# # Unrolling the pipelined item loops by two rounds, in the shared drivers

A Trainium2 kernel in raw Bass, reviewed for correctness before it was run.

## The reference

~~~python
import numpy as np
import jax
import jax.numpy as jnp
def _softmax(x, axis=-1):
    return jax.nn.softmax(x, axis=axis)
def _gelu(x):
    return jax.nn.gelu(x, approximate=True)
def _silu(x):
    return jax.nn.silu(x)
def _sigmoid(x):
    return jax.nn.sigmoid(x)
def _layernorm(x, axis=-1, eps=1e-05):
    m = jnp.mean(x, axis=axis, keepdims=True)
    v = jnp.var(x, axis=axis, keepdims=True)
    return (x - m) / jnp.sqrt(v + eps)
def _scatter_add(tgt, idx, src, axis=0):
    return tgt.at[idx].add(src)
def _segment_sum(src, seg, n):
    return jax.ops.segment_sum(src, seg, n)
kernel_name = 'mk_gnn_resnorm_d2_gnn_r8_c98f08'
def setup_inputs(seed: int=0):
    np.random.seed(seed)
    _w = jnp.asarray
    def _rec_inputs():
        import jax
        import jax.numpy as jnp
        _gk = jax.random.key(seed)
        x = -0.0003713 + 1 * jax.random.normal(jax.random.fold_in(_gk, 1), (6250, 128), jnp.float32)
        _s = jax.random.randint(jax.random.fold_in(_gk, 2), (100000,), 0, 6250, jnp.int32)
        _d = jax.random.randint(jax.random.fold_in(_gk, 3), (100000,), 0, 6250, jnp.int32)
        _loop = jnp.arange(6250, dtype=jnp.int32)
        src = jnp.concatenate([_s, _d, _loop])
        dst = jnp.concatenate([_d, _s, _loop])
        _o = jnp.argsort(dst, stable=True)
        src = src[_o]
        dst = dst[_o]
        edge_attr_32 = 0.000135552 + 1.00015 * jax.random.normal(jax.random.fold_in(_gk, 12), (206250, 32), jnp.float32)
        edge_attr_32_n2 = 0.000135552 + 1.00015 * jax.random.normal(jax.random.fold_in(_gk, 13), (206250, 32), jnp.float32)
        return (x, src, dst, edge_attr_32, edge_attr_32_n2)
    x, src, dst, edge_attr_32, edge_attr_32_n2 = _rec_inputs()
    def _L0_gnn_setup():
        import jax, jax.numpy as jnp
        import numpy as np
        N_NODES = 12500
        N_EDGES = 200000
        D = 128
        NEG_SLOPE = 0.2
        key = jax.random.key(seed)
        k1, k2, k3, k4, k5, k6 = jax.random.split(key, 6)
        x = jax.random.normal(k1, (N_NODES, D), dtype=jnp.float32)
        src = jax.random.randint(k2, (N_EDGES,), 0, N_NODES)
        dst = jax.random.randint(k3, (N_EDGES,), 0, N_NODES)
        W = jax.random.uniform(k4, (D, D), dtype=jnp.float32, minval=-1.0, maxval=1.0) / np.sqrt(D)
        a_left = jax.random.uniform(k5, (1, D), dtype=jnp.float32, minval=-1.0, maxval=1.0) / np.sqrt(D)
        a_right = jax.random.uniform(k6, (1, D), dtype=jnp.float32, minval=-1.0, maxval=1.0) / np.sqrt(D)
        return {'x': x, 'src': src, 'dst': dst, 'W': W, 'a_left': a_left, 'a_right': a_right}
    _L0_gnn_all = _L0_gnn_setup()
    _L0_gnn_in = {k: v for k, v in _L0_gnn_all.items() if k in ('W', 'a_left', 'a_right')}
    del _L0_gnn_all
    def _L1_gnn_setup():
        import jax, jax.numpy as jnp
        import numpy as np
        N_NODES = 12500
        N_EDGES = 200000
        NODE_DIM = 128
        EDGE_DIM = 32
        OUT_DIM = 128
        key = jax.random.key(seed)
        ks = jax.random.split(key, 8)
        x = jax.random.normal(ks[0], (N_NODES, NODE_DIM), dtype=jnp.float32)
        edge_index = jax.random.randint(ks[1], (2, N_EDGES), 0, N_NODES, dtype=jnp.int64)
        edge_attr = jax.random.normal(ks[2], (N_EDGES, EDGE_DIM), dtype=jnp.float32)
        edge_t = jax.random.normal(ks[3], (N_EDGES, EDGE_DIM), dtype=jnp.float32)
        in_m = NODE_DIM + 2 * EDGE_DIM
        Wm = jax.random.uniform(ks[4], (in_m, OUT_DIM), minval=-1.0, maxval=1.0) / np.sqrt(in_m)
        bm = jax.random.uniform(ks[5], (OUT_DIM,), minval=-1.0, maxval=1.0) / np.sqrt(in_m)
        Wr = jax.random.uniform(ks[6], (NODE_DIM, OUT_DIM), minval=-1.0, maxval=1.0) / np.sqrt(NODE_DIM)
        br = jax.random.uniform(ks[7], (OUT_DIM,), minval=-1.0, maxval=1.0) / np.sqrt(NODE_DIM)
        return {'x': x, 'edge_index': edge_index, 'edge_attr': edge_attr, 'edge_t': edge_t, 'Wm': Wm, 'bm': bm, 'Wr': Wr, 'br': br}
    _L1_gnn_all = _L1_gnn_setup()
    _L1_gnn_in = {k: v for k, v in _L1_gnn_all.items() if k in ('Wm', 'bm', 'Wr', 'br')}
    del _L1_gnn_all
    return {'x': x, 'src': src, 'dst': dst, 'edge_attr_32': edge_attr_32, 'edge_attr_32_n2': edge_attr_32_n2, 'L0_gnn_W': _L0_gnn_in['W'], 'L0_gnn_a_left': _L0_gnn_in['a_left'], 'L0_gnn_a_right': _L0_gnn_in['a_right'], 'L1_gnn_Wm': _L1_gnn_in['Wm'], 'L1_gnn_bm': _L1_gnn_in['bm'], 'L1_gnn_Wr': _L1_gnn_in['Wr'], 'L1_gnn_br': _L1_gnn_in['br']}
def reference(x, src, dst, edge_attr_32, edge_attr_32_n2, L0_gnn_W, L0_gnn_a_left, L0_gnn_a_right, L1_gnn_Wm, L1_gnn_bm, L1_gnn_Wr, L1_gnn_br):
    import jax
    import jax.numpy as jnp
    def _L0_gnn_ref(x, src, dst, W, a_left, a_right):
        import jax, jax.numpy as jnp
        import numpy as np
        N_NODES = 12500
        N_EDGES = 200000
        D = 128
        NEG_SLOPE = 0.2
        n = x.shape[0]
        h = x @ W.T
        e_l = h @ a_left.T
        e_r = h @ a_right.T
        e = e_l[src] + e_r[dst]
        e = jnp.where(e >= 0, e, NEG_SLOPE * e)
        e = e[:, 0]
        m = jax.ops.segment_max(e, dst, num_segments=n)
        m = jnp.where(jnp.isfinite(m), m, 0.0)
        ex = jnp.exp(e - m[dst])
        denom = jax.ops.segment_sum(ex, dst, num_segments=n)
        alpha = ex / jnp.maximum(denom[dst], 1e-38)
        msg = h[src] * alpha[:, None]
        out = jax.ops.segment_sum(msg, dst, num_segments=n)
        return out
    def _L1_gnn_ref(x, edge_index, edge_attr, edge_t, Wm, bm, Wr, br):
        import jax, jax.numpy as jnp
        import numpy as np
        N_NODES = 12500
        N_EDGES = 200000
        NODE_DIM = 128
        EDGE_DIM = 32
        OUT_DIM = 128
        row, col = (edge_index[0], edge_index[1])
        msg = jnp.concatenate([x[col], edge_attr, edge_t], axis=1)
        agg = jax.ops.segment_sum(msg, row, num_segments=x.shape[0])
        out = agg @ Wm + bm
        out = 0.5 * out + (x @ Wr + br)
        return out
    edge_index = jnp.stack([src, dst])
    x = _layernorm(x + _L0_gnn_ref(x, src, dst, L0_gnn_W, L0_gnn_a_left, L0_gnn_a_right), axis=-1)
    x = _layernorm(x + _L1_gnn_ref(x, edge_index, edge_attr_32, edge_attr_32_n2, L1_gnn_Wm, L1_gnn_bm, L1_gnn_Wr, L1_gnn_br), axis=-1)
    return x
_drawn_inputs = setup_inputs
def setup_inputs(seed=0):
    import zlib
    import numpy as np
    out = dict(_drawn_inputs(seed))
    spreads = {}
    factors = {'L0_gnn_a_right': 5.495, 'L1_gnn_bm': 4.885}
    for name, (base, spread) in spreads.items():
        noise = np.random.default_rng([zlib.crc32(name.encode()), seed]).standard_normal(out[name].shape)
        drawn = base * np.exp(spread * noise) if base else spread * noise
        out[name] = jnp.asarray(drawn.astype(out[name].dtype))
    for name, factor in factors.items():
        out[name] = (out[name] * factor).astype(out[name].dtype)
    return out
~~~

## The kernel before

This version passed the check below.

Parts that the change does not touch are left out, as marked.

~~~python
import concourse.bass as bass
from concourse import mybir
from contextlib import ExitStack
N = 6250
D = 128
E = 206250
FE = 64
P = 128
NB = (N + P - 1) // P
NBP = NB + 1
NP = NBP * P
PAD_NODE = NB * P
CH = 4
IT = CH * P
IT_BITS = IT.bit_length() - 1
EC = -(-(E + IT) // (P * 16)) * 16
EP = EC * P
SLOTS = 6
DEPTH = 3
K = -(-(E // IT + NB - DEPTH) // SLOTS) * SLOTS + DEPTH
KC = K + 2 * SLOTS
TW = D + 3
SW = D + 2
RW = D + 1
PARTS = 3
LAST = N - (NB - 1) * P
EARLY = 2
NG = 7
HG = 3
SKIP = float(1 << 22)
SLOPE = 0.2
EPS = 1e-5
LEAST = -1e30
MOST = 1e38
DST, SRC = 0, 1
assert K >= E // IT + NB and EP - IT >= E and K % SLOTS == DEPTH and KC <= 512 and IT == 1 << IT_BITS
f32, bf16, i32 = mybir.dt.float32, mybir.dt.bfloat16, mybir.dt.int32
ALU, ACT, AX = mybir.AluOpType, mybir.ActivationFunctionType, mybir.AxisListType
class Shared:
    pass
def at_least(eng, s, n):
    if not isinstance(n, int) or n > 0:
        eng.wait_ge(s, n)
def after(i, c, each):
    return i * each + each * (c // SLOTS + 1)
LOOPS = (K - DEPTH) // SLOTS
def skewed(eng, step):
    for c in range(DEPTH):
        step(0, c)
    with eng.Fori(0, LOOPS) as i:
        for c in range(DEPTH, DEPTH + SLOTS):
            step(i, c)
    for c in range(DEPTH, 2 * DEPTH):
        step(LOOPS, c)
def ahead(eng, work):
    for c in range(SLOTS):
        work(0, c)
    with eng.Fori(0, LOOPS - 1) as i:
        for c in range(SLOTS, 2 * SLOTS):
            work(i, c)
    for c in range(SLOTS, SLOTS + DEPTH):
        work(LOOPS - 1, c)
def item(i, c):
    return not isinstance(i, int) or 0 <= i * SLOTS + c < K
def setup_stage(nc, g, xn, xt, w, wt, a2, wm, wr, bm, br, src_h, dst_h):
    with ExitStack() as ctx:
        def sb(name, shape, dt=f32):
            return ctx.enter_context(nc.sbuf_tensor(name, shape, dt))
        def sem(name):
            return ctx.enter_context(nc.semaphore(name))
        HW = D + 2
        xts = sb("xt_sb", [P, NBP, P])
        w_sb = sb("w0_sb", [P, D])
        a_sb = sb("a_sb", [P, 2])
        wx = sb("wx", [P, HW])
        ids = sb("ids", [P, 2, EC], i32)
        hii = sb("hii", [P, 2, EC], i32)
        his = sb("his", [P, 2, EC], bf16)
        here = sb("here", [P, 2, EC], bf16)
        er_rest = sb("er_rest", [P, 2, NBP])
        elp = sb("elp", [P, NBP, 2])
        c128 = sb("c128", [P, P])
        cnt = sb("cnt", [P, 2, NBP])
        tot = sb("tot", [P, 2, NBP])
        run = sb("run", [P, 2, NBP])
        toti = sb("toti", [P, 2, NBP], i32)
        nit = sb("nit", [P, 2, NBP])
        itend = sb("itend", [P, 2, NBP])
        dlt = sb("dlt", [P, 2, NBP])
        junk = sb("junk", [P, NBP])
        col = sb("col", [P, 4])
        past = sb("past", [P, 2, KC])
        e0f = sb("e0f", [1, 2, KC])
        has = sb("has", [1, KC])
        low = sb("low", [P, 4])
        padrec = sb("padrec", [P, CH, RW])
        ps = [ctx.enter_context(nc.psum_tensor(f"ps_s{i}", [P, 512], f32)) for i in range(8)]
        s_ld, s_edge, s_tab, s_pad = (sem(f"su_{n}") for n in ("load", "edges", "table_stored", "pad_stored"))
        s_const, s_id, s_wx, s_wxc, s_h, s_hc, s_one, s_fix = (
            sem(f"su_{n}") for n in ("const", "ident", "wx", "wx_copied", "h", "h_copied", "one", "table_made"))
        s_low, s_lowt, s_lowm, s_lowb = (sem(f"su_{n}") for n in ("low", "low_turned", "low_least", "low_spread"))
        s_cnt, s_tot, s_col, s_it, s_itc, s_chain, s_padv = (
            sem(f"su_{n}") for n in ("counted", "totals", "columns", "items", "items_copied", "chain", "pad_made"))
        block = ctx.enter_context(nc.Block())
        groups = -(-NBP // HG)
        @block.sync
        def _(sp):
            sp.dma_start(ids[:, 0, :], dst_h.rearrange("(p c) -> p c", p=P)).then_inc(s_edge, 16)
            for to, of in ((w_sb[:, :], w), (wx[:, 0:D], wt), (a_sb[:, :], a2),
                           (xts[:, :, :], xt.rearrange("p (b n) -> p b n", n=P)),
                           (g.x[:, :, :], xn.rearrange("(b p) d -> p b d", p=P)),
                           (g.wmr[:, 0:D], wm[0:D, :]), (g.wm2[:, :], wm[D:D + FE, :]), (g.wmr[:, D:2 * D], wr),
                           (g.brow[:, 0, :], bm), (g.brow[:, 1, :], br)):
                sp.dma_start(to, of).then_inc(s_ld, 16)
            sp.dma_start(ids[:, 1, :], src_h.rearrange("(p c) -> p c", p=P)).then_inc(s_edge, 16)
            sp.wait_ge(s_fix, 1)
            sp.dma_start(g.table_d.rearrange("(b p) w -> p b w", p=P), g.table[:, :, :]).then_inc(s_tab, 16)
            sp.wait_ge(s_padv, 2)
            sp.dma_start(g.rec_d[E:E + IT, :].rearrange("(p j) w -> p j w", p=P), padrec[:, :, :]).then_inc(s_pad, 16)
            sp.wait_ge(s_tab, 16)
            sp.wait_ge(s_pad, 16)
            sp.wait_ge(s_ld, 160)
        @block.gpsimd
        def _(pool):
            pool.iota(g.iota[:, :], pattern=[[1, 512]], base=0, channel_multiplier=0, allow_small_or_imprecise_dtypes=True).then_inc(s_const, 1)
            pool.memset(g.ones[:, :], 1.0).then_inc(s_const, 1)
            pool.memset(g.onesb[:, :], 1.0).then_inc(s_const, 1)
            pool.iota(g.part[:, :], pattern=[[0, 1]], base=0, channel_multiplier=1, allow_small_or_imprecise_dtypes=True).then_inc(s_const, 1)
            pool.memset(c128[:, :], float(P)).then_inc(s_const, 1)
            pool.memset(cnt[:, :, NB:NBP], 0.0).then_inc(s_const, 1)
            pool.memset(g.ident[:, :], 0.0).then_inc(s_id, 1)
            pool.memset(g.tri[:, :], 0.0).then_inc(s_id, 1)
            pool.wait_ge(s_id, 2)
            pool.affine_select(out=g.ident[:, :], in_=g.ident[:, :], compare_op=ALU.not_equal, fill=1.0,
                               base=0, pattern=[[-1, P]], channel_multiplier=1).then_inc(s_id, 1)
            pool.affine_select(out=g.tri[:, :], in_=g.tri[:, :], compare_op=ALU.is_ge, fill=1.0,
                               base=0, pattern=[[-1, P]], channel_multiplier=1).then_inc(s_id, 1)
            pool.memset(padrec[:, :, 0:RW - 1], 0.0).then_inc(s_padv, 1)
            pool.memset(padrec[:, :, RW - 1:RW], float(PAD_NODE)).then_inc(s_padv, 1)
            pool.memset(g.acc[:, :, :], 0.0).then_inc(s_const, 1)
            pool.memset(g.erm[:, :, 1:2], LEAST).then_inc(s_const, 1)
            pool.memset(g.erm_parts[:, :, :, 1], 0.0).then_inc(s_const, 1)
            pool.wait_ge(s_id, 3)
            pool.tensor_copy(g.identb[:, :], g.ident[:, :]).then_inc(s_const, 1)
            pool.wait_ge(s_const, 1)
            pool.tensor_copy(g.iotab[:, :], g.iota[:, 0:P]).then_inc(s_const, 1)
        @block.scalar
        def _(act):
            act.wait_ge(s_wx, 1)
            nc.scalar.activation(wx[:, D:HW], ps[7][:, 0:2], ACT.Copy).then_inc(s_wxc, 1)
            for i in range(groups):
                nb = min(HG, NBP - HG * i)
                act.wait_ge(s_h, i + 1)
                nc.scalar.activation(g.table[:, HG * i:HG * i + nb, 0:HW],
                                     ps[i % 4][:, 0:nb * HW].rearrange("p (b w) -> p b w", w=HW), ACT.Copy).then_inc(s_hc, 1)
        @block.tensor
        def _(pe):
            pe.wait_ge(s_ld, 160)
            nc.tensor.matmul(ps[7][:, 0:2], w_sb[:, :], a_sb[:, :], start=True, stop=True).then_inc(s_wx, 1)
            pe.wait_ge(s_wxc, 1)
            for i in range(groups):
                at_least(pe, s_hc, i - 3)
                for n in range(min(HG, NBP - HG * i)):
                    h = nc.tensor.matmul(ps[i % 4][:, n * HW:(n + 1) * HW], xts[:, HG * i + n, :], wx[:, :], start=True, stop=True)
                h.then_inc(s_h, 1)
            pe.wait_ge(s_low, 1)
            pe.wait_ge(s_id, 4)
            pe.wait_ge(s_const, 3)
            nc.tensor.matmul(ps[6][0:1, 0:P], low[:, 0:1], g.ident[:, :], start=True, stop=True).then_inc(s_lowt, 1)
            pe.wait_ge(s_lowm, 1)
            nc.tensor.matmul(ps[6][:, P:P + 1], g.ones[0:1, :], low[0:1, 1:2], start=True, stop=True).then_inc(s_lowb, 1)
            pe.wait_ge(s_cnt, 1)
            nc.tensor.matmul(ps[4][:, 0:2 * NBP], g.ones[:, :], cnt[:, :, :].rearrange("p a b -> p (a b)"), start=True, stop=True).then_inc(s_tot, 1)
            for a in range(2):
                pe.wait_ge(s_col, 1)
                at_least(pe, s_itc, a)
                nc.tensor.matmul(ps[0][:, 0:KC], c128[0:NB, :], past[0:NB, a, :], start=True, stop=True)
                nc.tensor.matmul(ps[1][0:1, 0:KC], col[0:NB, 2 * a + 1:2 * a + 2], past[0:NB, a, :], start=True, stop=True).then_inc(s_it, 1)
        @block.vector
        def _(dve):
            chain = [0]
            def link(ins):
                chain[0] += 1
                ins.then_inc(s_chain, 1)
                dve.wait_ge(s_chain, chain[0])
            dve.wait_ge(s_hc, groups)
            nc.vector.tensor_reduce(low[:, 0:1], g.table[:, :, D], axis=AX.X, op=ALU.min).then_inc(s_low, 1)
            link(nc.vector.tensor_copy(g.erm[:, :, 0], g.table[:, :, D + 1]))
            nc.vector.memset(g.table[:, :, D + 1:SW], 1.0).then_inc(s_one, 1)
            dve.wait_ge(s_lowt, 1)
            nc.vector.tensor_reduce(low[0:1, 1:2], ps[6][0:1, 0:P], axis=AX.X, op=ALU.min).then_inc(s_lowm, 1)
            dve.wait_ge(s_edge, 16)
            link(nc.vector.tensor_scalar(hii[:, 0, :], ids[:, 0, :], 7, None, ALU.arith_shift_right))
            link(nc.vector.tensor_copy(his[:, 0, :], hii[:, 0, :]))
            dve.wait_ge(s_lowb, 1)
            link(nc.vector.tensor_copy(g.elmin[:, :], ps[6][:, P:P + 1]))
            link(nc.vector.tensor_scalar(g.ermin[:, :, :], g.erm[:, :, 0:1], g.elmin[:, 0:1], None, ALU.add))
            for h in range(PARTS):
                link(nc.vector.tensor_copy(g.erm_parts[:, :, h, 0], (g.erm[:, :, 0], er_rest[:, 0, :], er_rest[:, 1, :])[h]))
                if h + 1 < PARTS:
                    link(nc.vector.tensor_tensor(er_rest[:, h, :], (g.erm[:, :, 0], er_rest[:, 0, :])[h], g.erm_parts[:, :, h, 0], ALU.subtract))
            link(nc.vector.tensor_scalar(elp[:, :, 0], g.table[:, :, D], g.elmin[:, 0:1], None, ALU.subtract))
            parts = g.table[:, :, SW:TW].bitcast(bf16)
            link(nc.vector.tensor_copy(parts[:, :, 0], elp[:, :, 0]))
            link(nc.vector.tensor_tensor(elp[:, :, 1], elp[:, :, 0], parts[:, :, 0], ALU.subtract))
            dve.wait_ge(s_one, 1)
            nc.vector.tensor_copy(parts[:, :, 1], elp[:, :, 1]).then_inc(s_fix, 1)
            dve.wait_ge(s_edge, 32)
            link(nc.vector.tensor_scalar(hii[:, 1, :], ids[:, 1, :], 7, None, ALU.arith_shift_right))
            link(nc.vector.tensor_copy(his[:, 1, :], hii[:, 1, :]))
            dve.wait_ge(s_const, 11)
            with dve.Fori(0, NB) as b:
                for a in range(2):
                    dve.wait_ge(s_chain, b * 2 + chain[0] + a - 1)
                    nc.vector.tensor_scalar(here[:, a, :], his[:, a, :], g.iota[:, bass.ds(b, 1)], 0.0, ALU.is_equal, ALU.add,
                                            accum_out=cnt[:, a, bass.ds(b, 1)]).then_inc(s_chain, 1)
            chain[0] += 2 * NB
            dve.wait_ge(s_chain, chain[0])
            nc.vector.tensor_copy(low[:, 2:3], cnt[:, 0, 0:1]).then_inc(s_cnt, 1)
            dve.wait_ge(s_tot, 1)
            link(nc.vector.tensor_copy(tot[:, :, :].rearrange("p a b -> p (a b)"), ps[4][:, 0:2 * NBP]))
            link(nc.vector.tensor_scalar(toti[:, :, :], tot[:, :, :], float(IT - 1), None, ALU.add))
            link(nc.vector.tensor_scalar(toti[:, :, :], toti[:, :, :], IT_BITS, None, ALU.arith_shift_right))
            link(nc.vector.tensor_copy(nit[:, :, :], toti[:, :, :]))
            for a in range(2):
                link(nc.vector.tensor_tensor_scan(itend[:, a, :], g.ones[:, 0:NBP], nit[:, a, :], 0.0, ALU.mult, ALU.add))
            link(nc.vector.tensor_tensor_scan(run[:, SRC, :], g.ones[:, 0:NBP], tot[:, SRC, :], 0.0, ALU.mult, ALU.add))
            link(nc.vector.tensor_tensor(g.base[:, :], run[:, SRC, :], tot[:, SRC, :], ALU.subtract))
            link(nc.vector.scalar_tensor_tensor(dlt[:, :, :], nit[:, :, :], -float(IT), tot[:, :, :], ALU.mult, ALU.add))
            for a in range(2):
                for i, t in enumerate((itend, dlt)):
                    link(nc.vector.scalar_tensor_tensor(junk[:, :], t[:, a, :], 1.0, g.ident[:, 0:NBP], ALU.mult, ALU.mult,
                                                        accum_out=col[:, 2 * a + i:2 * a + i + 1]))
                link(nc.vector.tensor_scalar(past[:, a, :], g.iota[:, 0:KC], col[:, 2 * a:2 * a + 1], None, ALU.is_ge))
            nc.vector.tensor_copy(low[:, 3:4], col[:, 0:1]).then_inc(s_col, 1)
            for a, cap in ((DST, EP - IT), (SRC, E)):
                dve.wait_ge(s_it, a + 1)
                link(nc.vector.tensor_copy(g.b128[:, a, :], ps[0][:, 0:KC]))
                if a == DST:
                    link(nc.vector.tensor_scalar(g.nid[:, :], g.b128[:, DST, :], g.part[:, 0:1], None, ALU.add))
                link(nc.vector.tensor_scalar(g.bt[:, a, :], g.b128[0:1, a, :], 1.0 / P, None, ALU.mult))
                link(nc.vector.scalar_tensor_tensor(e0f[:, a, :], g.iota[0:1, 0:KC], float(IT), ps[1][0:1, 0:KC], ALU.mult, ALU.add))
                nc.vector.tensor_scalar(g.e0t[:, a, :], e0f[:, a, :], float(cap), None, ALU.min).then_inc(s_itc, 1)
                if a == DST:
                    link(nc.vector.tensor_scalar(e0f[:, a, :], e0f[:, a, :], float(E), None, ALU.min))
                    link(nc.vector.memset(has[:, :], 0.0))
                    link(nc.vector.tensor_tensor(has[:, 0:KC - 1], e0f[:, a, 1:KC], e0f[:, a, 0:KC - 1], ALU.subtract))
                    link(nc.vector.tensor_scalar(g.filled[:, :], has[:, :], float(P - 1), None, ALU.add))
                    link(nc.vector.tensor_scalar(g.filled[:, :], g.filled[:, :], P.bit_length() - 1, None, ALU.arith_shift_right))
                    link(nc.vector.tensor_scalar(g.filled[:, :], g.filled[:, :], 1, None, ALU.max))
                    link(nc.vector.tensor_scalar(has[:, :], g.filled[:, :], 16.0, None, ALU.mult))
                    for s in range(SLOTS):
                        link(nc.vector.tensor_tensor_scan(e0f[:, a, s:KC:SLOTS], g.ones[0:1, 0:len(range(s, KC, SLOTS))], has[:, s:KC:SLOTS],
                                                          0.0, ALU.mult, ALU.add))
                    link(nc.vector.tensor_copy(g.moved[:, :], e0f[:, a, :]))
def first_layer_stage(nc, g, meta_h):
    with ExitStack() as ctx:
        def sb(name, shape, dt=f32):
            return ctx.enter_context(nc.sbuf_tensor(name, shape, dt))
        def sem(name):
            return ctx.enter_context(nc.semaphore(name))
        def bank(name, dt=f32):
            return ctx.enter_context(nc.psum_tensor(name, [P, CH * P], dt))
        meta = sb("meta1", [P, SLOTS, CH, 2], i32)
        rows = sb("rows", [P, SLOTS, CH, TW])
        rel = sb("rel1", [P, 2, CH])
        hot = sb("hot1", [P, DEPTH, CH, P], bf16)
        apart = sb("apart", [P, CH, P], bf16)
        hot_t = sb("hot_t1", [P, 2, CH * P], bf16)
# ... lines 270 to 272 left out
        sc = sb("sc", [P, 2, 4, CH])
        fade = sb("fade", [P, DEPTH, 1])
        ps_t = [bank(f"ps_t{i}", bf16) for i in range(2)]
        ps_x = [bank(f"ps_x{i}") for i in range(2)]
# ... lines 277 to 287 left out
        def _(sp):
# ... lines 289 to 294 left out
            ahead(sp, load)
            load(LOOPS - 1, SLOTS + DEPTH)
        @block.gpsimd
        def _(pool):
            def gather(i, c):
# ... lines 300 to 304 left out
                for j in range(CH):
                    with pool.If(filled > j):
                        pool.indirect_dma_start(out=rows[:, s, j, :], out_offset=None, in_=g.table_d,
                                                in_offset=bass.IndirectOffsetOnAxis(ap=meta[:, s, j, 0:1], axis=0)).then_inc(gathered[s], 16)
# ... lines 309 to 312 left out
        def _(act):
            def mark(i, c):
# ... lines 315 to 322 left out
                at_least(act, s_turned, k - 2)
                nc.scalar.activation(hot[:, c % DEPTH, :, :], apart[:, :, :], ACT.Relu, scale=-1.0, bias=1.0).then_inc(s_hot, 1)
            def step(i, c):
                k = i * SLOTS + c
                if isinstance(k, int) and k == 0:
# ... lines 328 to 337 left out
                if item(i, c - 1):
                    act.wait_ge(s_grown, k)
                    at_least(act, s_acc, k - 3)
                    nc.scalar.activation(fade[:, (c - 1) % DEPTH, :], mx[:, (c - 1) % 2, 4:5], ACT.Exp, scale=-1.0).then_inc(s_fade, 1)
                if item(i, c + 1):
                    mark(i, c + 1)
            skewed(act, step)
        @block.tensor
        def _(pe):
            def step(i, c):
                k = i * SLOTS + c
                u, v = c % 2, (c - 1) % 2
                b = pe.value_load(g.bt[0:1, DST, bass.ds(k - 1, 1)], min_val=0, max_val=NB) if item(i, c - 1) else None
                if item(i, c):
                    pe.wait_ge(s_hot, k + 1)
                    at_least(pe, s_hot_t, k - 1)
                    for j in range(CH):
                        mm = nc.tensor.transpose(ps_t[u][:, j * P:(j + 1) * P], hot[:, c % DEPTH, j, :], g.identb[:, :])
                    mm.then_inc(s_turned, 1)
                if item(i, c):
# ... lines 358 to 374 left out
                if item(i, c - 2):
# ... lines 376 to 379 left out
                    mm.then_inc(s_out, 1)
            skewed(pe, step)
        @block.vector
        def _(dve):
# ... lines 384 to 392 left out
            def within(i, c):
                k = i * SLOTS + c
                dve.wait_ge(meta_in[c % SLOTS], after(i, c, 16))
                nc.vector.tensor_scalar(rel[:, c % 2, :], meta[:, c % SLOTS, :, 1], -1.0, g.b128[:, DST, bass.ds(k, 1)], ALU.mult, ALU.add).then_inc(s_rel, 1)
            def step(i, c):
                k = i * SLOTS + c
                u, v = c % 2, (c - 1) % 2
# ... lines 400 to 440 left out
                if b3 is not None:
                    dve.wait_ge(s_out, k - 2)
                    dve.wait_ge(s_fade, k - 2)
                    at_least(dve, s_acc, k - 3)
                    nc.vector.scalar_tensor_tensor(g.acc[:, b3, :], g.acc[:, b3, :], fade[:, c % DEPTH, :],
                                                   ps_o[v][:, 0:SW].unsqueeze(1), ALU.mult, ALU.add).then_inc(s_acc, 1)
                if one:
# ... lines 448 to 452 left out
                if two:
                    dve.wait_ge(s_p, k - 1)
                    nc.vector.scalar_tensor_tensor(wgt[:, u, :, :], sc[:, u, 3, :].unsqueeze(2).to_broadcast([P, CH, P]), MOST,
                                                   hot[:, (c - 2) % DEPTH, :, :], ALU.min, ALU.mult).then_inc(s_wgt, 1)
            skewed(dve, step)
def norm_project_stage(nc, g):
    with ExitStack() as ctx:
        def sb(name, shape, dt=f32):
            return ctx.enter_context(nc.sbuf_tensor(name, shape, dt))
        def sem(name):
            return ctx.enter_context(nc.semaphore(name))
# ... lines 464 to 469 left out
        ps_t = ctx.enter_context(nc.psum_tensor("ps_f", [P, 1024], f32))
        ps_y = [ctx.enter_context(nc.psum_tensor(f"ps_y{i}", [P, 1024], f32)) for i in range(2)]
        ps_r = ctx.enter_context(nc.psum_tensor("ps_r", [P, 1024], f32))
# ... lines 473 to 575 left out
def record_stage(nc, g, meta_h, dst_h, feat_h):
    with ExitStack() as ctx:
        def sb(name, shape, dt=f32):
            return ctx.enter_context(nc.sbuf_tensor(name, shape, dt))
        def sem(name):
            return ctx.enter_context(nc.semaphore(name))
# ... lines 582 to 596 left out
        ps_p = [ctx.enter_context(nc.psum_tensor(f"ps_p{i}", [P, 512], f32)) for i in range(2)]
        ps_g = [ctx.enter_context(nc.psum_tensor(f"ps_g{i}", [P, 512], f32)) for i in range(2)]
# ... lines 599 to 623 left out
        def _(pool):
            def scatter(i, c):
# ... lines 626 to 631 left out
                for j in range(CH):
                    with pool.If(filled > j):
                        pool.indirect_dma_start(out=g.rec_d, out_offset=bass.IndirectOffsetOnAxis(ap=to[:, s, j:j + 1], axis=0),
                                                in_=rec[:, s, j, :], in_offset=None,
# ... lines 636 to 638 left out
        def _(act):
            def step(i, c):
                k = i * SLOTS + c
                if item(i, c):
# ... lines 643 to 649 left out
                if item(i, c - 1):
                    act.wait_ge(s_got, k)
                    act.wait_ge(edge_in[(c - 1) % SLOTS], after(i, c - 1, 48))
                    nc.scalar.activation(rec[:, (c - 1) % SLOTS, :, 0:D], ps_g[(c - 1) % 2][:, :].rearrange("p (j n) -> p j n", n=P),
                                         ACT.Copy).then_inc(s_rec, 1)
            skewed(act, step)
        @block.tensor
        def _(pe):
            def step(i, c):
                k = i * SLOTS + c
                if not item(i, c):
# ... lines 661 to 680 left out
                mm.then_inc(s_got, 1)
            skewed(pe, step)
        @block.vector
        def _(dve):
            def step(i, c):
                k = i * SLOTS + c
                u, v, s = c % 2, (c - 1) % 2, c % SLOTS
# ... lines 688 to 732 left out
                if new:
                    nc.vector.tensor_copy(rec[:, s, :, RW - 1], meta[:, s, :, 0]).then_inc(s_src, 1)
            skewed(dve, step)
def sum_stage(nc, g):
    with ExitStack() as ctx:
        def sb(name, shape, dt=f32):
            return ctx.enter_context(nc.sbuf_tensor(name, shape, dt))
        def sem(name):
            return ctx.enter_context(nc.semaphore(name))
        def upper(words):
            return words.bitcast(bf16)[:, :, 1::2]
        rec = sb("rec3", [P, SLOTS, CH, RW])
        left = sb("left", [P, DEPTH, 2, CH, D])
        rel = sb("rel3", [P, DEPTH, CH])
        apart = sb("apart3", [P, EARLY, P], bf16)
        hot = sb("hot3", [P, DEPTH, CH, P], bf16)
        ps_a = [ctx.enter_context(nc.psum_tensor(f"ps_a{i}", [P, 512], f32)) for i in range(DEPTH)]
        rec_in = [sem(f"rec_in{i}") for i in range(SLOTS)]
# ... lines 751 to 762 left out
        def _(pool):
            def step(i, c):
                k = i * SLOTS + c
                if not item(i, c):
                    return
                u = c % DEPTH
                pool.wait_ge(s_left, k + 1)
                at_least(pool, s_sum, k - DEPTH + 1)
                nc.gpsimd.tensor_tensor(left[:, u, 1, :, :], left[:, u, 0, :, :], upper(left[:, u, 0, :, :]), ALU.subtract).then_inc(s_rest, 1)
            skewed(pool, step)
        @block.scalar
        def _(act):
            def step(i, c):
                k = i * SLOTS + c
                if not item(i, c):
                    return
                u = c % DEPTH
                act.wait_ge(s_rel, k + 1)
                at_least(act, s_hot_a, k)
# ... lines 782 to 784 left out
                act.wait_ge(s_apart, k + 1)
                at_least(act, s_sum, k - DEPTH + 1)
                nc.scalar.activation(hot[:, u, 0:EARLY, :], apart[:, :, :], ACT.Relu, scale=-1.0, bias=1.0).then_inc(s_hot_a, 1)
            skewed(act, step)
        @block.tensor
        def _(pe):
            def step(i, c):
                k = i * SLOTS + c
                if not item(i, c):
                    return
                u, s = c % DEPTH, c % SLOTS
                parts = (rec[:, s, :, 0:D], left[:, u, 0, :, :], left[:, u, 1, :, :])
                pe.wait_ge(s_hot_a, k + 1)
                pe.wait_ge(s_hot_b, k + 1)
                at_least(pe, s_acc, k - DEPTH + 1)
                for h in range(PARTS):
                    if h > 0:
# ... lines 802 to 805 left out
                mm.then_inc(s_sum, 1)
            skewed(pe, step)
        @block.vector
        def _(dve):
            def step(i, c):
                k = i * SLOTS + c
                u, v, s = c % DEPTH, (c - 2) % DEPTH, c % SLOTS
                if item(i, c):
                    dve.wait_ge(rec_in[s], after(i, c, 16))
                    at_least(dve, s_sum, k - DEPTH + 1)
                    nc.vector.tensor_scalar(rel[:, u, :], rec[:, s, :, RW - 1], g.b128[:, SRC, bass.ds(k, 1)], None, ALU.subtract).then_inc(s_rel, 1)
                    nc.vector.tensor_tensor(left[:, u, 0, :, :], rec[:, s, :, 0:D], upper(rec[:, s, :, 0:D]), ALU.subtract).then_inc(s_left, 1)
# ... lines 818 to 823 left out
                if b is not None:
                    dve.wait_ge(s_sum, k - 1)
                    at_least(dve, s_acc, k - 2)
                    nc.vector.tensor_tensor(g.sums[:, b, :], g.sums[:, b, :], ps_a[v][:, 0:D].unsqueeze(1), ALU.add).then_inc(s_acc, 1)
            skewed(dve, step)
def norm_store_stage(nc, g, out):
    with ExitStack() as ctx:
        def sb(name, shape, dt=f32):
            return ctx.enter_context(nc.sbuf_tensor(name, shape, dt))
        def sem(name):
            return ctx.enter_context(nc.semaphore(name))
# ... lines 835 to 885 left out
def gnn_two_layers(nc, xn, xt, w, wt, a2, wm, wr, bm, br, src_h, dst_h, meta_h, feat_h, out):
    with ExitStack() as ctx:
        def sb(name, shape, dt=f32):
            return ctx.enter_context(nc.sbuf_tensor(name, shape, dt))
        g = Shared()
        g.table_d = nc.dram_tensor("node_table", (NP, TW), f32).ap()
        g.rec_d = nc.dram_tensor("records", (E + IT, RW), f32).ap()
        g.x = sb("x", [P, NBP, D])
        first = sb("first", [P, NBP, PARTS * D // 2])
        g.acc = first[:, :, 0:SW]
        g.parts = first[:, :, :].bitcast(bf16).rearrange("p b (h d) -> p b h d", h=PARTS)
        second = sb("second", [P, NBP, TW])
        g.table = second[:, :, :]
# ... lines 899 to 927 left out
def kernel(x, src, dst, edge_attr_32, edge_attr_32_n2, L0_gnn_W, L0_gnn_a_left, L0_gnn_a_right,
           L1_gnn_Wm, L1_gnn_bm, L1_gnn_Wr, L1_gnn_br):
    import numpy as np
    import concourse.bacc as bacc
    from concourse.bass_utils import run_bass_kernel_spmd
    def rows(a, n, fill):
# ... lines 934 to 947 left out
    args = [nc.dram_tensor(n, a.shape, mybir.dt.from_np(a.dtype), kind="ExternalInput").ap() for n, a in ins.items()]
    args.append(nc.dram_tensor("out", (N, D), f32, kind="ExternalOutput").ap())
# ... lines 950 to 953 left out
~~~

## The change

The stages walk the work items in rounds of six, with one hardware loop trip per round. The new helper `rounds` puts two rounds in each trip, so that each engine takes about half as many branches and loop steps. An odd last round is written out with a constant index. `skewed` and `ahead` both call the helper, and the item numbers, buffer slots and semaphore targets are meant to stay as they were.

~~~diff
--- before.py
+++ after.py
@@ -43,22 +43,26 @@
         eng.wait_ge(s, n)
 def after(i, c, each):
     return i * each + each * (c // SLOTS + 1)
 LOOPS = (K - DEPTH) // SLOTS
+def rounds(eng, n, first, work):
+    with eng.Fori(0, n // 2) as pair:
+        i = pair * 2
+        for c in range(first, first + 2 * SLOTS):
+            work(i, c)
+    if n % 2:
+        for c in range(first, first + SLOTS):
+            work(n - 1, c)
 def skewed(eng, step):
     for c in range(DEPTH):
         step(0, c)
-    with eng.Fori(0, LOOPS) as i:
-        for c in range(DEPTH, DEPTH + SLOTS):
-            step(i, c)
+    rounds(eng, LOOPS, DEPTH, step)
     for c in range(DEPTH, 2 * DEPTH):
         step(LOOPS, c)
 def ahead(eng, work):
     for c in range(SLOTS):
         work(0, c)
-    with eng.Fori(0, LOOPS - 1) as i:
-        for c in range(SLOTS, 2 * SLOTS):
-            work(i, c)
+    rounds(eng, LOOPS - 1, SLOTS, work)
     for c in range(SLOTS, SLOTS + DEPTH):
         work(LOOPS - 1, c)
 def item(i, c):
     return not isinstance(i, int) or 0 <= i * SLOTS + c < K
~~~

## The check

The check is the build for the chip, then a run in the instruction-level simulator with its race detector on. The run must end, and the outputs must be finite and agree with the reference within bounds. The ways it can end:

A. it passes
B. a data race: two accesses to the same memory (SBUF, PSUM or DRAM) that nothing orders, a PSUM bank conflict among them
C. a semaphore race: a wait that different increments can meet, or an increment or clear that is not ordered with a wait and can change what the wait sees
D. deadlock or hang: instructions wait on each other for ever, whether the build finds the cycle, the simulator stops, or the run times out
E. NaN or inf turns up in an output or on the way
F. wrong values: finite, but they differ from the reference by more than the check allows
G. a read of memory that was never written or still holds another tile's data, or an access out of bounds
H. the build refuses the kernel: no space, an operand or instruction that the hardware rules do not allow, or a check of the builder such as low-precision accumulation
I. the chip stops the program with an error

## The review, before the run

**Trip counts.** NB = 49 and E // IT = 402, so K = 75·6 + 3 = 453, LOOPS = 75 and KC = 465.

- `skewed` used to run c = 3..8 for i = 0..74, which is k = 3..452. It now runs 37 pairs with i = 0, 2, …, 72 and c = 3..14, reaching k = 446. The constant tail `work(74, 3..8)` covers 447..452, and the epilogue covers 453..455. No item is lost or repeated.
- `ahead` has n = 74, which is even, so it has no tail. Pairs cover k = 6..449 and the epilogue covers 450..452.

**Slots and parities.** i·6 is a multiple of 2, 3 and 6, so `c % 2`, `c % DEPTH` and `c % SLOTS` still select the buffer of item k when c reaches 17. Safe.

**Semaphore targets.** `after` gives each·(i + c // 6 + 1), which is each·(k // 6 + 1) for any c. Waits written in k are linear. Safe.

**Expressions and registers.** `pair * 2` is scaled again by `i * SLOTS + c`. Setup already uses `b * 2 + chain[0]`. The body doubles, but the `b` that the PE step loads lives for one step. Small build risk.

**Indices.** k + 1 stays far below KC, and constant indices already occur in the prologue and epilogue.

**The constant tail against the guards.** This place deserves the least trust. `item` returns True whenever i is not an int. In the old last loop trip (i = 74, c = 8), `if item(i, c + 1): mark(i, c + 1)` therefore ran for k = 453, one past the end.

The vector side must have run `within` for 453 too, because `mark` consumes its result. The loader feeds that extra item: after `ahead(sp, load)` comes `load(LOOPS - 1, SLOTS + DEPTH)`, which is k = 74·6 + 9 = 453.

In the new tail i is the int 74, so `item(74, 9)` tests 453 < 453 and is False. The look-ahead disappears, assuming the vector call has the same guard. An unguarded call would have waited for unloaded items in the old epilogue. No engine hangs, since nobody needs the 454th `s_rel` or `s_hot`.

The extra load is still issued. It writes slot 3 of `meta` and raises `meta_in[3]` to 76·16 = 1216. The only visible wait for that value was `dve.wait_ge(meta_in[c % SLOTS], after(i, c, 16))` with (74, 9). The last wait on that slot is now for k = 447, at 1200. The visible end of the sync program has no closing wait. The gathers, if driven by `ahead`, stop at 452.

The first stage can then leave its block with a DMA write to `meta` that nothing has observed. Its SBUF is released and the norm stage allocates over it. An engine barrier does not wait for this DMA, which SP issued. The Trainium skill, "DMA: Bandwidth & Descriptors", says only the full completion semaphore shows that the data has landed.

In time the transfer is probably finished, because several items follow it, so the values should be right. A detector that works from ordering would still see two unordered writes to the same bytes. If `meta_in[3]` is cleared or reused, its last increments are also unordered, which would be a semaphore fault. Setup ends with explicit waits on `s_tab`, `s_pad` and `s_ld`, so the code elsewhere does close its DMAs.

**Other stages.** The record and sum steps shown use `item(i, c)` and look only backwards. For them the constant tail gives the same answers as the loop did. PSUM banks and the `s_acc`, `s_sum` and `s_out` waits keep the same k.

**Numerics.** The same operations run on the same items. Item 453 never reached an accumulator.

**What could rescue it.** A hidden wait on the last `meta_in`, or a detector that ignores a transfer long finished, would let it pass.

Chances: A 30%, B 39%, C 16%, D 5%, E 1%, F 2%, G 2%, H 4%, I 1%.
Forecast: B.

## The result

The version failed with a data race.

~~~text
RaceCondition: Single-core race (core 0)
WRITE(den) without proper synchronization with prior op WRITE(meta1) that updates meta_in3 to 1216, but this WRITE only waited on meta_in3 >= 1200. The prior op is SDMA packets on HWDGE queue of SP (qSPDynamicHW) engines 0,1,2,3,4,5,6,7,8,9,10,11,12,13,14,15 (#467 on engine 0).
Prior Instruction I-821 :  SP DMACopy out=[dt.int32@meta1_set+24:[[48, 128], [2, 4], [1, 2]], R64[SP_bcreg0_lo:SP_bcreg0_hi]] in=[dt.int32@meta_h_set:R[SP_tmp_819][[2, 128], [256, 4], [1, 2]], R64[SP_bcreg0_lo:SP_bcreg0_hi]] queue=qSPDynamicHW mode=Copy oob_is_err=True cce_op=AluOpType.bypass single_packet=False ant_dge_precooked=True  update:S[meta_in3]+=16
Current Instruction I-5945 : DVE TensorScalarPtr out=[dt.float32@den_set:[[98, 128], [1, 49]]] in=[dt.float32@first_set+129:[[9600, 128], [192, 49]], 0.00000000000000000000000000000000000001] op0=AluOpType.max reverse0=False op1=AluOpType.bypass reverse1=False apply_transpose=False is_tensor_scalar_addr=False is_scalar_tensor_tensor=False is_tensor_tensor_scan=False negate_second_output=False  update:S[np_denominator]++1
~~~

## The repair

A later version passed the same check. Against the failing version:

~~~diff
--- before.py
+++ after.py
@@ -292,18 +292,19 @@
         def _(sp):
             def load(i, c):
                 s, k = c % SLOTS, i * SLOTS + c
                 e0 = sp.value_load(g.e0t[0:1, DST, bass.ds(k, 1)], min_val=0, max_val=EP - IT)
                 at_least(sp, s_rel, k - SLOTS + 1)
                 at_least(sp, s_out, k - SLOTS + 1)
                 sp.dma_start(meta[:, s, :, :], meta_h[bass.ds(e0, IT), :].rearrange("(j p) w -> p j w", p=P)).then_inc(meta_in[s], 16)
             ahead(sp, load)
             load(LOOPS - 1, SLOTS + DEPTH)
+            sp.wait_ge(meta_in[K % SLOTS], after(LOOPS - 1, SLOTS + DEPTH, 16))
         @block.gpsimd
         def _(pool):
             def gather(i, c):
                 s, k = c % SLOTS, i * SLOTS + c
                 filled = pool.value_load(g.filled[0:1, bass.ds(k, 1)], min_val=0, max_val=CH)
                 pool.wait_ge(meta_in[s], after(i, c, 16))
                 at_least(pool, s_out, k - SLOTS + 1)
                 pool.sem_inc(s_pass, 1)
                 for j in range(CH):
~~~

## Why

The cause is the written-out odd round in `rounds`, together with a load that stands outside the loops.

**Where the last wait went.** K = 453 and LOOPS = 75, so `skewed` runs 37 pairs. It then calls `work(n - 1, c)` with i as the Python int 74 and c = 3..8. The guard `return not isinstance(i, int) or 0 <= i * SLOTS + c < K` is always True for a loop register and exact for an int.

Before the change, the step with i = 74 and c = 8 was the last one in the hardware loop. Its look-ahead `if item(i, c + 1): mark(i, c + 1)` therefore ran for item 74·6 + 9 = 453, one past the end. On the vector side, `within` holds the wait `dve.wait_ge(meta_in[c % SLOTS], after(i, c, 16))`. For (74, 9) that is slot 3 at 74·16 + 16·2 = 1216.

After the change, `item(74, 9)` tests 453 < 453 and is False, and the epilogue's `item(75, 3)` is False for the same reason. The last look-ahead into slot 3 is now the one for item 447. It is made in the last pair, for (72, 15), and waits for 72·16 + 16·3 = 1200.

**What stayed.** `load(LOOPS - 1, SLOTS + DEPTH)` still issues item 453. It writes slot 3 of `meta1`, which starts at element 3·CH·2 = 24; the message shows `meta1_set+24`. It is the 76th load of that slot (items 3, 9, …, 453), so it raises `meta_in3` to 76·16 = 1216.

**The report.** No wait orders the next user of those bytes after this DMA. A later stage's `den` occupies storage that `meta1` gave up. The DVE write of `den` had "only waited on meta_in3 >= 1200". Both numbers fall out of the count above.

**The repair.** One line does it: `sp.wait_ge(meta_in[K % SLOTS], after(LOOPS - 1, SLOTS + DEPTH, 16))`. K % SLOTS = 3 and the target is 1216, so SP cannot leave the stage until the last load has landed. This is a cure, because it adds the missing completion wait on the engine that issued the DMA. It is also the form the setup stage already uses, for example `sp.wait_ge(s_tab, 16)`. The repair leaves `rounds`, `skewed`, `ahead` and the guard alone, and the version with this one line passed.

In the old code as printed, the one wait that covers this load is the one in the over-run look-ahead, which consumed the extra item.

**Not involved.** The doubling of the loop body is not the fault, nor is `pair * 2`: the slots and targets keep the same k. The call in `ahead` has n = 74, an even number, so it emits no tail. Record and sum stages appear in neither the message nor the repair.

**Another way, not run.** In the printed code nothing is left that needs item 453, so deleting `load(LOOPS - 1, SLOTS + DEPTH)` should also remove the race. That holds for an odd LOOPS as here; with an even one the look-ahead would run past the end again and wait for a load that is never issued.

**Not settled.** The vector line that calls `within` is left out, so its guard is inferred from the `mark` call, from the earlier pass and from the reported 1200. How the end of the block carries SP's wait to DVE is not shown either; the passing repair implies that it does.

## On a chip

Harm on a chip is possible but unlikely: a late load would put int32 metadata over `den` and could give wrong values; only the full completion count shows that a DMA has landed (the Trainium skill, "DMA: Bandwidth & Descriptors"). By the code, load 453 is issued once `s_out` reaches 448 and five items still follow it, so it has probably landed by then, though nothing guarantees this. No run on a chip is shown.

## The review in hindsight

The review forecast B and named the cause. The step that decided it was evaluating the guard in the written-out round: "In the new tail i is the int 74, so `item(74, 9)` tests 453 < 453 and is False". It then asked what the lost look-ahead had been waiting for.

It found the producer that remained, `load(LOOPS - 1, SLOTS + DEPTH)`, and put numbers on it: slot 3, 1216 raised, 1200 waited for. The tool printed the same slot (`meta1_set+24`, `meta_in3`) and both counts. It also foresaw that the next stage would be allocated over `meta` and that this would trip the detector.

The vector call site is left out, and the review said it was assuming the same guard there. Its reason holds: an unguarded call would have waited in the old epilogue for items that are never loaded. The result shows no real flaw in the argument.

## What to carry to other kernels

When loop trips are peeled or written out, check every guard that treats a Python int differently from a loop register: the same item can take another branch. For each DMA that a stage issues, find the wait that sees its last increment, and count the last target against the last value raised. If that wait sits only in a look-ahead past the end, put a completion wait before the buffer's storage is released, and check that the next user of those bytes is ordered after that wait.
